# A change to a kernel

A Trainium2 kernel in Tile for eight cores. Each change is traced through the code before it is run; then its result is given, and at the end why.

## The inputs

From the reference program:

~~~python
kernel_name = 'mk_cond_seq_d1_seqx_r4_a1ac83'
~~~

The reference program's inputs, by name, type and shape, before any split over the cores:

~~~text
x: bfloat16 [8, 512, 256]
cond_1024: bfloat16 [8, 256]
L0_cond_ln1_w: bfloat16 [256]
L0_cond_ln1_b: bfloat16 [256]
L0_cond_ln2_w: bfloat16 [256]
L0_cond_ln2_b: bfloat16 [256]
L0_cond_wq: bfloat16 [256, 256]
L0_cond_bq: bfloat16 [256]
L0_cond_wk: bfloat16 [256, 256]
L0_cond_bk: bfloat16 [256]
L0_cond_wv: bfloat16 [256, 256]
L0_cond_bv: bfloat16 [256]
L0_cond_wo: bfloat16 [256, 256]
L0_cond_bo: bfloat16 [256]
L0_cond_wt_attn: bfloat16 [256, 512]
L0_cond_bt_attn: bfloat16 [512]
L0_cond_wt_ffn: bfloat16 [256, 512]
L0_cond_bt_ffn: bfloat16 [512]
L0_cond_w1: bfloat16 [256, 1024]
L0_cond_b1: bfloat16 [1024]
L0_cond_w2: bfloat16 [1024, 256]
L0_cond_b2: bfloat16 [256]
~~~

## The kernel

This version passes the check below.

~~~python
import numpy as np
from contextlib import ExitStack
from concourse import bass, mybir, masks
from concourse.libnrt import PhysicalAddress, logical_to_physical_core_id
from concourse.kernels.custom_comms.operand import get_peer_info
DT = mybir.dt
BF = DT.bfloat16
F32 = DT.float32
AF = mybir.ActivationFunctionType
OP = mybir.AluOpType
AX = mybir.AxisListType
ET = mybir.EngineType
P = "L0_cond_"
EPS = 1e-5
def input_shard_spec():
    return {
        "x": (("core_a", "core_b", "hbm"), None, None),
        "cond_1024": (("core_a", "core_b", "hbm"), None),
    }
def chip_cores(arm):
    base = arm.logical - arm.logical % 8
    return arm.logical % 8, [
        PhysicalAddress.from_phys(logical_to_physical_core_id(base + r, arm.node_id_4), node_id=arm.node_id_4)
        for r in range(8)
    ]
def kernel(tc, ins, outs):
    nc = tc.nc
    out = outs[0]
    W = {k[len(P):]: v for k, v in ins.items() if k.startswith(P)}
    with ExitStack() as es:
        const = es.enter_context(tc.sbuf_pool(name="const", bufs=1))
        work = es.enter_context(tc.sbuf_pool(name="work", bufs=2))
        ppool = es.enter_context(tc.sbuf_pool(name="ppool", bufs=10))
        pS = es.enter_context(tc.psum_pool(name="pS", bufs=2))
        pE = es.enter_context(tc.psum_pool(name="pE", bufs=3))
        pO = es.enter_context(tc.psum_pool(name="pO", bufs=1))
        every = const.tile([128, 8, 4, 256], BF, name="every")
        cc = es.enter_context(tc.collective(replica_groups=[list(range(8))], shared_outs=[every[:]], sems=3))
        def row(ap, n):
            return ap[:].rearrange("(a b) -> a b", b=n)
        def wide(nm, c, d):
            t = const.tile([128, c, d], BF, name="w_" + nm)
            return t, W[nm][:, :].rearrange("(c p) d -> p c d", p=128)
        x = const.tile([128, 4, 256], BF, name="x")
        rows = const.tile([10, 128], BF, name="rows")
        rows2 = const.tile([18, 128], BF, name="rows2")
        qkrows = const.tile([8, 128], BF, name="qkrows")
        brow = const.tile([1, 256], BF, name="brow")
        b2b = const.tile([128, 256], BF, name="b2b")
        rowoff = {}
        for base, lst in ((2, (("ln1_w", 2), ("ln1_b", 2), ("bt_attn", 4))),
                          (10, (("ln2_w", 2), ("ln2_b", 2), ("bt_ffn", 4), ("b1", 8), ("bv", 2)))):
            for nm, k in lst:
                rowoff[nm] = (base, k)
                base += k
        def load_row(eng, nm):
            o, k = rowoff[nm]
            t, o = (rows, o) if o < 10 else (rows2, o - 10)
            eng.dma_start(out=t[o:o + k, :], in_=row(W[nm], 128))
        def load_qk(eng, i, nm):
            eng.dma_start(
                out=qkrows[4 * i:4 * i + 4, :].rearrange("g (j e) -> g j e", e=32)[:, :, 1:17],
                in_=W[nm][:].rearrange("(g j e) -> g j e", g=4, e=16))
        wta, wta_d = wide("wt_attn", 2, 512)
        w_q, wq_d = wide("wq", 2, 256)
        w_k, wk_d = wide("wk", 2, 256)
        wv, wv_d = wide("wv", 2, 256)
        wo, wo_d = wide("wo", 2, 256)
        wtf, wtf_d = wide("wt_ffn", 2, 512)
        w1, w1_d = wide("w1", 2, 1024)
        w2, w2_d = wide("w2", 8, 256)
        dummy = const.tile([128, 512], BF, name="dummy")
        nc.vector.memset(dummy[:], 0.0)
        nc.vector.memset(qkrows[:], 0.0)
        epsc = const.tile([128, 1], F32, name="epsc")
        nc.vector.memset(epsc[:], EPS)
        xsrc = ins["x"][0, :, :].rearrange("(p t) d -> p t d", t=4)
        nc.sync.dma_start(out=x[:, 0:2, :], in_=xsrc[:, 0:2, :])
        nc.scalar.dma_start(out=x[:, 2:4, :], in_=xsrc[:, 2:4, :])
        load_row(nc.gpsimd, "ln1_w")
        load_row(nc.gpsimd, "ln1_b")
        nc.scalar.dma_start(out=rows[0:2, :], in_=ins["cond_1024"][0, :].rearrange("(a b) -> a b", b=128))
        load_row(nc.gpsimd, "bt_attn")
        nc.sync.dma_start(out=wta[:], in_=wta_d)
        nc.sync.dma_start(out=w_q[:], in_=wq_d)
        nc.sync.dma_start(out=w_k[:], in_=wk_d)
        nc.scalar.preload_act_table_set("natural_log_exp_and_others")
        ident = const.tile([128, 128], BF, name="ident")
        masks.make_identity(nc, ident[:])
        load_qk(nc.gpsimd, 0, "bq")
        load_qk(nc.gpsimd, 1, "bk")
        wqp = const.tile([128, 2, 16, 32], BF, name="wqp")
        wkp = const.tile([128, 2, 16, 32], BF, name="wkp")
        nc.vector.memset(wqp[:], 0.0)
        nc.vector.memset(wkp[:], 0.0)
        ones = const.tile([1, 128], BF, name="ones")
        nc.vector.memset(ones[:], 1.0)
        kadd = const.tile([128, 4], F32, name="kadd")
        nc.gpsimd.memset(kadd[:], 0.0)
        for j in range(4):
            nc.gpsimd.memset(kadd[32 * j:32 * j + 1, :], 1.0)
        for c in range(2):
            nc.gpsimd.tensor_copy(wqp[:, c, :, 1:17], w_q[:, c, :].rearrange("p (h e) -> p h e", e=16))
        for c in range(2):
            nc.gpsimd.tensor_copy(wkp[:, c, :, 1:17], w_k[:, c, :].rearrange("p (h e) -> p h e", e=16))
        nms = []
        for i in range(4):
            t = const.tile([128, 4, 32], BF, name=f"nm{i}")
            nc.gpsimd.memset(t[:], 0.0)
            nms.append(t)
        vaug = const.tile([128, 4, 16, 17], BF, name="vaug")
        nc.gpsimd.memset(vaug[:, :, :, 16:17], 1.0)
        nc.sync.dma_start(out=wv[:], in_=wv_d)
        nc.sync.dma_start(out=wo[:], in_=wo_d)
        nc.sync.dma_start(out=wtf[:], in_=wtf_d)
        for nm in ("bv", "ln2_w", "ln2_b", "bt_ffn", "b1"):
            load_row(nc.sync, nm)
        nc.sync.dma_start(out=brow[:], in_=row(W["bo"], 256))
        nc.sync.dma_start(out=w1[:], in_=w1_d)
        nc.sync.dma_start(out=w2[:], in_=w2_d)
        nc.sync.dma_start(out=b2b[:], in_=W["b2"][:].partition_broadcast(128))
        vec = const.tile([128, 28], F32, name="vec")
        vecb = const.tile([128, 28], BF, name="vecb")
        qkb = const.tile([128, 8], F32, name="qkb")
        def col(nm):
            o, k = rowoff[nm]
            return vec[:, o:o + k]
        def modvec_pe(wt, nm):
            ps = pE.tile([128, 4], F32, name="ps_t" + nm, tag="E")
            for j in range(4):
                for c in range(2):
                    nc.tensor.matmul(ps[:, j:j + 1], wt[:, c, j * 128:(j + 1) * 128], vecb[:, c:c + 1], start=(c == 0), stop=(c == 1))
            return ps
        def modvec_dve(ps, btname, wname, bname, nm):
            u = const.tile([128, 4], F32, name="u" + nm)
            nc.vector.tensor_add(u[:], ps[:], col(btname))
            A = const.tile([128, 2], F32, name="A" + nm)
            B = const.tile([128, 2], F32, name="B" + nm)
            nc.vector.scalar_tensor_tensor(A[:], u[:, 2:4], 1.0, col(wname), op0=OP.add, op1=OP.mult)
            nc.vector.scalar_tensor_tensor(B[:], u[:, 2:4], 1.0, col(bname), op0=OP.add, op1=OP.mult)
            nc.vector.tensor_add(B[:], B[:], u[:, 0:2])
            return A, B
        es.enter_context(tc.manual_schedule(engines={ET.PE, ET.Activation, ET.DVE}))
        OM = pO.tile([128, 512], F32, name="OM")
        def warm(n):
            for _ in range(n):
                S = pS.tile([128, 2, 512], F32, name="S", tag="S")
                nc.tensor.matmul(S[:, 0, :], dummy[:, 0:128], dummy[:], start=True, stop=True)
        z = const.tile([128, 4, 256], BF, name="z")
        st = const.tile([128, 4, 6], F32, name="st1")
        mv = const.tile([128, 4, 2], F32, name="mv1")
        rs = const.tile([128, 4], F32, name="rs1")
        for t in range(4):
            nc.vector.bn_stats(st[:, t, :], x[:, t, :])
        for t in range(4):
            nc.vector.bn_aggr(mv[:, t, :], st[:, t, :])
        nc.scalar.activation(rs[:], mv[:, :, 1], AF.Ln, bias=epsc[:, 0:1])
        nc.scalar.activation(rs[:], rs[:], AF.Exp, scale=-0.5)
        warm(11)
        ps_r = pE.tile([128, 512], BF, name="ps_r", tag="E")
        nc.tensor.transpose(ps_r[:, 0:10], rows[:, :], ident[0:10, 0:10])
        nc.vector.tensor_copy(vecb[:, 0:10], ps_r[:, 0:10])
        nc.vector.tensor_copy(vec[:, 0:10], ps_r[:, 0:10])
        ps1 = modvec_pe(wta, "1")
        A1, B1 = modvec_dve(ps1, "bt_attn", "ln1_w", "ln1_b", "1")
        for t in range(4):
            nc.vector.tensor_scalar(z[:, t, :], x[:, t, :], mv[:, t, 0:1], rs[:, t:t + 1], op0=OP.subtract, op1=OP.mult)
        warm(10)
        ps_q = pE.tile([128, 512], BF, name="ps_q", tag="E")
        nc.tensor.transpose(ps_q[:, 0:8], qkrows[:, :], ident[0:8, 0:8])
        nc.vector.tensor_copy(qkb[:], ps_q[:, 0:8])
        nc.vector.tensor_add(qkb[:, 4:8], qkb[:, 4:8], kadd[:])
        xnT = const.tile([128, 2, 512], BF, name="xnT")
        zT = [pE.tile([128, 512], BF, name=f"zT{c}", tag="E") for c in range(2)]
        for t in range(4):
            for c in range(2):
                nc.tensor.transpose(zT[c][:, t * 128:(t + 1) * 128], z[:, t, c * 128:(c + 1) * 128], ident[:])
        nc.vector.tensor_scalar(xnT[:, 0, :], zT[0][:], A1[:, 0:1], B1[:, 0:1], op0=OP.mult, op1=OP.add)
        nc.scalar.activation(xnT[:, 1, :], zT[1][:], AF.Identity, bias=B1[:, 1:2], scale=A1[:, 1:2])
        qT = [const.tile([128, 512], BF, name=f"qT{i}") for i in range(4)]
        kT = [const.tile([128, 512], BF, name=f"kT{i}") for i in range(4)]
        def proj(which, hg, eng, t0=0, t1=4):
            wp, lst, off = (wqp, qT, 0) if which == "q" else (wkp, kT, 4)
            ts_ = slice(t0 * 128, t1 * 128)
            ps = pE.tile([128, 512], F32, name="ps_qk", tag="E")
            for c in range(2):
                nc.tensor.matmul(ps[:, ts_], wp[:, c, 4 * hg:4 * hg + 4, :].rearrange("p h e -> p (h e)"), xnT[:, c, ts_], start=(c == 0), stop=(c == 1))
            bias = qkb[:, off + hg:off + hg + 1]
            if eng == "v":
                nc.vector.tensor_scalar_add(lst[hg][:, ts_], ps[:, ts_], bias)
            else:
                nc.scalar.activation(lst[hg][:, ts_], ps[:, ts_], AF.Identity, bias=bias)
        def vproj(half):
            ps = pE.tile([128, 2, 256], F32, name="ps_v", tag="E")
            for i in range(2):
                kt = 2 * half + i
                for c in range(2):
                    nc.tensor.matmul(ps[:, i, :], xnT[:, c, kt * 128:(kt + 1) * 128], wv[:, c, :], start=(c == 0), stop=(c == 1))
            nc.scalar.copy(vaug[:, 2 * half:2 * half + 2, :, 0:16], ps[:].rearrange("p k (h e) -> p k h e", e=16))
        proj("q", 0, "v", 0, 1)
        proj("k", 0, "a")
        proj("q", 1, "v", 0, 1)
        proj("k", 1, "a")
        xb = const.tile([128, 4, 256], F32, name="xb")
        L = {}
        def late1():
            ps = pE.tile([128, 512], BF, name="ps_r2", tag="E")
            nc.tensor.transpose(ps[:, 0:18], rows2[:, :], ident[0:18, 0:18])
            nc.scalar.copy(vecb[:, 10:28], ps[:, 0:18])
            nc.scalar.copy(vec[:, 10:28], ps[:, 0:18])
        def late2():
            L["ps"] = modvec_pe(wtf, "2")
        def late3():
            L["AB2"] = modvec_dve(L["ps"], "bt_ffn", "ln2_w", "ln2_b", "2")
        def late4():
            ps = pE.tile([128, 256], F32, name="ps_bo", tag="E")
            o = rowoff["bv"][0]
            for c in range(2):
                nc.tensor.matmul(ps[:], vecb[:, o + c:o + c + 1].to_broadcast([128, 128]), wo[:, c, :], start=(c == 0), stop=False)
            nc.tensor.matmul(ps[:], ones[:, :], brow[:, :], start=False, stop=True)
            bob = const.tile([128, 256], F32, name="bob")
            nc.scalar.copy(bob[:], ps[:])
            for t in range(4):
                nc.gpsimd.tensor_add(xb[:, t, :], bob[:], x[:, t, :])
        x1 = const.tile([128, 4, 256], F32, name="x1")
        x1b = const.tile([128, 4, 256], F32, name="x1b")
        x2T = const.tile([128, 2, 512], BF, name="x2T")
        hT = const.tile([128, 8, 512], BF, name="hT")
        y = const.tile([128, 4, 256], BF, name="y")
        O = OM[:, 0:272].rearrange("p (h e) -> p h e", e=17)
        mT = OM[:, 272:400]
        Pb, Q2 = {}, {}
        def pair(p):
            u = p // 2
            hg = u % 4
            return u // 4, hg, 2 * ((p % 2) ^ (hg // 2))
        def s_pe(p):
            qt, hg, j0 = pair(p)
            S = pS.tile([128, 2, 512], F32, name="S", tag="S")
            for i in range(2):
                r = slice(32 * (j0 + i), 32 * (j0 + i) + 17)
                nc.tensor.matmul(S[:, i, :], qT[hg][r, qt * 128:(qt + 1) * 128], kT[hg][r, :], start=True, stop=True)
            return S
        def s_max(p, S):
            qt, hg, j0 = pair(p)
            nc.vector.tensor_reduce(nms[hg][:, j0:j0 + 2, 0], S[:], axis=AX.X, op=OP.max, negate=True)
        def shift(u):
            qt, hg = u // 4, u % 4
            nc.tensor.matmul(mT, nms[hg][:].rearrange("p j e -> p (j e)"), ident[:], start=True, stop=False)
            nc.tensor.matmul(mT, ident[:], qT[hg][:, qt * 128:(qt + 1) * 128], start=False, stop=True)
            q2 = work.tile([128, 128], BF, name="q2", bufs=4)
            nc.scalar.copy(q2[:], mT)
            Q2[u] = q2
        def scoresT(p):
            qt, hg, j0 = pair(p)
            Es = [pE.tile([128, 4, 128], F32, name="E", tag="E") for i in range(2)]
            for kt in range(4):
                for i in range(2):
                    r = slice(32 * (j0 + i), 32 * (j0 + i) + 17)
                    nc.tensor.matmul(Es[i][:, kt, :], kT[hg][r, kt * 128:(kt + 1) * 128], Q2[p // 2][r, :], start=True, stop=True)
            for i in range(2):
                Pt = ppool.tile([128, 4, 128], BF, name="Pt")
                nc.scalar.activation(Pt[:], Es[i][:], AF.Exp, scale=0.25)
                Pb[(p // 2, j0 + i)] = Pt
        def av(u):
            hg = u % 4
            for j in range(4):
                Pt = Pb[(u, j)]
                h = 4 * hg + j
                for kt in range(4):
                    nc.tensor.matmul(O[:, h, :], Pt[:, kt, :], vaug[:, kt, h, :], start=(kt == 0), stop=(kt == 3))
        T = {}
        def post(qt):
            qs = slice(qt * 128, (qt + 1) * 128)
            def s1():
                rec = work.tile([128, 16], F32, name="rec")
                nc.vector.reciprocal(rec[:], O[:, :, 16])
                on = work.tile([128, 16, 16], BF, name="on")
                nc.vector.tensor_mul(on[:], O[:, :, 0:16], rec[:].unsqueeze(2).to_broadcast([128, 16, 16]))
                T["on"] = on
            def s2():
                ps = pE.tile([128, 2, 128], BF, name="oT_ps", tag="E")
                onf = T["on"][:].rearrange("p h e -> p (h e)")
                for c in range(2):
                    nc.tensor.transpose(ps[:, c, :], onf[:, c * 128:(c + 1) * 128], ident[:])
                oT = work.tile([128, 2, 128], BF, name="oT")
                nc.vector.tensor_copy(oT[:], ps[:])
                T["oT"] = oT
            def s3():
                ps = pE.tile([128, 256], F32, name="w_ps", tag="E")
                for c in range(2):
                    nc.tensor.matmul(ps[:], T["oT"][:, c, :], wo[:, c, :], start=(c == 0), stop=(c == 1))
                nc.vector.tensor_add(x1[:, qt, :], ps[:], xb[:, qt, :])
                st2 = work.tile([128, 6], F32, name="st2")
                mv2 = work.tile([128, 2], F32, name="mv2")
                nc.vector.bn_stats(st2[:], x1[:, qt, :])
                nc.vector.bn_aggr(mv2[:], st2[:])
                rs2 = work.tile([128, 1], F32, name="rs2")
                nc.scalar.activation(rs2[:], mv2[:, 1:2], AF.Ln, bias=epsc[:, 0:1])
                nc.scalar.activation(rs2[:], rs2[:], AF.Exp, scale=-0.5)
                nc.gpsimd.tensor_add(x1b[:, qt, :], x1[:, qt, :], b2b[:])
                T["mv2"], T["rs2"] = mv2, rs2
            def s4():
                z2 = work.tile([128, 256], BF, name="z2")
                nc.vector.tensor_scalar(z2[:], x1[:, qt, :], T["mv2"][:, 0:1], T["rs2"][:, 0:1], op0=OP.subtract, op1=OP.mult)
                T["z2"] = z2
            def s5():
                A2, B2 = L["AB2"]
                ps = pE.tile([128, 2, 128], BF, name="zT2", tag="E")
                for c in range(2):
                    nc.tensor.transpose(ps[:, c, :], T["z2"][:, c * 128:(c + 1) * 128], ident[:])
                for c in range(2):
                    nc.vector.tensor_scalar(x2T[:, c, qs], ps[:, c, :], A2[:, c:c + 1], B2[:, c:c + 1], op0=OP.mult, op1=OP.add)
            return [s1, s2, s3, s4, s5]
        def ffn1(t0, t1, f):
            n = (t1 - t0) * 128
            ts_ = slice(t0 * 128, t1 * 128)
            ps = pE.tile([128, 512], F32, name="h_ps", tag="E")
            for c in range(2):
                nc.tensor.matmul(ps[:, 0:n], w1[:, c, f * 128:(f + 1) * 128], x2T[:, c, ts_], start=(c == 0), stop=(c == 1))
            o = rowoff["b1"][0] + f
            nc.scalar.activation(hT[:, f, ts_], ps[:, 0:n], AF.Gelu, bias=vec[:, o:o + 1])
        def ffn2(t):
            ps = pE.tile([128, 256], F32, name="y_ps", tag="E")
            for f in range(8):
                nc.tensor.matmul(ps[:], hT[:, f, t * 128:(t + 1) * 128], w2[:, f, :], start=(f == 0), stop=(f == 7))
            nc.vector.tensor_add(y[:, t, :], ps[:], x1b[:, t, :])
        outv = out[:, :, :].rearrange("r (p t) d -> p r t d", t=4)
        def ship(i, t0, t1):
            for arm in tc.SwitchCoreId([ET.Pool, ET.SP], n=128):
                rank, pas = chip_cores(arm)
                if rank == 0:
                    if i == 0:
                        cc.wait_entry_barrier(synchronizes=[])
                    nc.sync.dma_start(out=outv[:, 0, t0:t1, :], in_=y[:, t0:t1, :])
                    inc = sum(bin(get_peer_info(pas[r], arm.pa).peer_dma_mask).count("1") for r in range(1, 8))
                    cc.wait_inc(cc.sems[i], inc, acquire=[every[:, :, t0:t1, :]])
                    nc.sync.dma_start(out=outv[:, 1:8, t0:t1, :], in_=every[:, 1:8, t0:t1, :])
                else:
                    p = get_peer_info(arm.pa, pas[0])
                    cc.remote_dma(every[:, rank, t0:t1, :], y[:, t0:t1, :], remote_sem=cc.sems[i],
                                  pid=p.peer_pid, routing_id=p.peer_routing_id, dma_engine_mask=p.peer_dma_mask)
        plan = {}
        def at(t, fn, *a):
            plan.setdefault(t, []).append((fn, a))
        LAG = 4
        NP = 32
        at(1, proj, "k", 2, "a")
        at(2, proj, "q", 2, "a", 0, 1)
        at(3, proj, "k", 3, "a")
        at(4, proj, "q", 3, "a", 0, 1)
        at(5, vproj, 0)
        at(6, vproj, 1)
        at(7, proj, "q", 0, "a", 1, 4)
        at(8, late1)
        at(9, proj, "q", 1, "a", 1, 4)
        at(10, late2)
        at(11, proj, "q", 2, "a", 1, 4)
        at(12, late3)
        at(12, late4)
        at(13, proj, "q", 3, "a", 1, 4)
        for u in range(16):
            at(2 * u + 7, av, u)
        for qt in range(3):
            b = 8 * qt + 6 + 7
            for k, fn in enumerate(post(qt)):
                at(b + 1 + k, fn)
        b = 8 + 6 + 7 + 6
        G = b
        for f in range(8):
            at(b, ffn1, 0, 2, f)
        at(b + 1, ffn2, 0)
        at(b + 2, ffn2, 1)
        at(b + 2, ship, 0, 0, 2)
        for p in range(NP + LAG):
            if p < NP:
                S = s_pe(p)
            if p >= LAG:
                scoresT(p - LAG)
            if p < NP:
                s_max(p, S)
            if p % 2 == 1 and p >= 3 and p // 2 - 1 < 16:
                shift(p // 2 - 1)
            for fn, a in plan.pop(p, []):
                fn(*a)
        for t in sorted(plan):
            for fn, a in plan[t]:
                fn(*a)
        for fn in post(3):
            fn()
        for f in range(8):
            ffn1(2, 3, f)
        for f in range(8):
            ffn1(3, 4, f)
        ffn2(2)
        ship(1, 2, 3)
        ffn2(3)
        ship(2, 3, 4)
~~~

## The check

Each version is built for the chip and then run in the instruction-level simulator with its race detector on. The run must end, and the outputs must be finite and agree with the reference within bounds. A version can fail by a data race, a semaphore race, a deadlock, NaN or inf, wrong values, a read of memory that it has not written, or a refusal by the build. The simulator fills memory that was never written with NaN and refuses most reads of bytes that still belong to an earlier tile. Tile gives a tile its slot at its first write; tiles of one tag take their slots in the order in which the code first writes them, while other ready work may be reordered; a deadlock over slots is found when the kernel is built.

## Change 1, to the kernel above

~~~diff
--- before.py
+++ after.py
@@ -230,10 +230,10 @@
         O = OM[:, 0:272].rearrange("p (h e) -> p h e", e=17)
         mT = OM[:, 272:400]
         Pb, Q2 = {}, {}
+        flip = {}
         def pair(p):
             u = p // 2
-            hg = u % 4
-            return u // 4, hg, 2 * ((p % 2) ^ (hg // 2))
+            return u // 4, u % 4, 2 * ((p % 2) ^ flip[u])
         def s_pe(p):
             qt, hg, j0 = pair(p)
             S = pS.tile([128, 2, 512], F32, name="S", tag="S")
@@ -343,49 +343,57 @@
         plan = {}
         def at(t, fn, *a):
             plan.setdefault(t, []).append((fn, a))
-        LAG = 4
         NP = 32
-        at(1, proj, "k", 2, "a")
-        at(2, proj, "q", 2, "a", 0, 1)
-        at(3, proj, "k", 3, "a")
-        at(4, proj, "q", 3, "a", 0, 1)
-        at(5, vproj, 0)
-        at(6, vproj, 1)
-        at(7, proj, "q", 0, "a", 1, 4)
+        FT = 27
+        NF = 4
+        at(0, proj, "k", 2, "a")
+        at(1, proj, "q", 2, "a", 0, 1)
+        at(2, proj, "k", 3, "a")
+        at(3, proj, "q", 3, "a", 0, 1)
+        at(3, vproj, 0)
+        at(4, vproj, 1)
+        at(6, proj, "q", 0, "a", 1, 4)
         at(8, late1)
-        at(9, proj, "q", 1, "a", 1, 4)
+        at(8, proj, "q", 1, "a", 1, 4)
         at(10, late2)
-        at(11, proj, "q", 2, "a", 1, 4)
+        at(10, proj, "q", 2, "a", 1, 4)
         at(12, late3)
-        at(12, late4)
-        at(13, proj, "q", 3, "a", 1, 4)
+        at(12, proj, "q", 3, "a", 1, 4)
+        at(14, late4)
+        for k in range(8):
+            at(FT + k // 2, ffn1, 0, 2, k)
+        at(FT + NF, ffn2, 0)
+        at(FT + NF + 1, ffn2, 1)
+        at(FT + NF + 1, ship, 0, 0, 2)
+        epos = {}
+        step = 0
+        for e in range(NP):
+            step = max(step, e + 4)
+            while FT <= step < FT + NF:
+                step += 1
+            epos[step] = e
+            step += 1
+        estep = {e: t for t, e in epos.items()}
         for u in range(16):
-            at(2 * u + 7, av, u)
+            at(estep[2 * u + 1] + 2, av, u)
         for qt in range(3):
-            b = 8 * qt + 6 + 7
+            b = estep[8 * qt + 7] + 2
             for k, fn in enumerate(post(qt)):
                 at(b + 1 + k, fn)
-        b = 8 + 6 + 7 + 6
-        G = b
-        for f in range(8):
-            at(b, ffn1, 0, 2, f)
-        at(b + 1, ffn2, 0)
-        at(b + 2, ffn2, 1)
-        at(b + 2, ship, 0, 0, 2)
-        for p in range(NP + LAG):
-            if p < NP:
-                S = s_pe(p)
-            if p >= LAG:
-                scoresT(p - LAG)
-            if p < NP:
-                s_max(p, S)
-            if p % 2 == 1 and p >= 3 and p // 2 - 1 < 16:
-                shift(p // 2 - 1)
-            for fn, a in plan.pop(p, []):
+        for t in range(max(estep.values()) + 3):
+            if t % 2 == 1 and t >= 3 and t // 2 - 1 < 16:
+                shift(t // 2 - 1)
+            if t < NP:
+                if t % 2 == 0:
+                    flip[t // 2] = 1 - pair(epos[t])[2] // 2 if t in epos else 0
+                S = s_pe(t)
+            if t in epos:
+                scoresT(epos[t])
+            if t < NP:
+                s_max(t, S)
+            for fn, a in plan.pop(t, []):
                 fn(*a)
-        for t in sorted(plan):
-            for fn, a in plan[t]:
-                fn(*a)
+        assert not plan, plan.keys()
         for fn in post(3):
             fn()
         for f in range(8):
~~~

### Trace

1. The hunks, in the order of the diff.
 - `flip = {}` is new, and `pair` uses `flip[u]` where it used `hg // 2`. It picks head slices of `nms`, rows of `qT`, `kT` and `Q2`, and the keys of `Pb`.
 - The early `proj`/`vproj` calls move up one or two steps. `late4` moves from 12 to 14 (tag E, `xb`).
 - `ffn1` for tiles 0 and 1 is spread over steps 27 to 30, with `ffn2` and `ship` after it (tag E, `hT`, `y`, `cc.sems[0]`).
 - `epos`/`estep` replace the fixed `LAG` for `scoresT`. `av` and `post` follow `estep` (Pt, `O`).
 - In the loop, `shift` moves to the top of the step (`mT`, q2). The trailing plan loop becomes an assert.

2. The step table by hand. `step = max(step, e + 4)` gives e=0 at 4, e=1 at 5, and so on to e=22 at 26. For e=23 the value is 27, and the while loop carries it to 31. Then e=24 is at 32 and e=31 at 39. The loop is `range(39 + 3)`, steps 0 to 41. Is any planned call left over? The largest key is `av(15)` at `estep[31] + 2` = 41. `post(2)` starts from `estep[23] + 2` = 33 and takes 34 to 38. Every key is reached, so the assert holds.

3. Is `flip[u]` always set before `pair` reads it? At even t, `flip[t // 2]` is assigned before `s_pe(t)`. Its right side calls `pair(epos[t])`, with e = t-4 for t=4..26, so it reads `flip[t // 2 - 2]`, which exists.
 - Values: flip[0]=flip[1]=0, since 0 and 2 are not in `epos`. At t=4, `pair(0)` has j0=0, so flip[2]=1. At t=6, flip[3]=1. At t=8, `pair(4)` has j0=2, so flip[4]=0. The pattern 0,0,1,1 repeats to u=13.
 - t=28 and t=30 are not in `epos`, so flip[14]=flip[15]=0, where the old value was 1. A unit's two pairs still give j0=0 and j0=2 in some order, and `s_max`, `scoresT` and `Pb` all use the same value. Each of the four heads is covered once, so the values are unaffected.

4. Could the new flips put two row tiles into one PSUM bank? `S[:, i, :]` is 512 fp32, a bank for each i; `Es[0]` and `Es[1]` are separate tiles of 4*128 fp32, one bank each. Within a bank all matmuls of a tile use one row range. An S slot reused between `s_pe` tiles has `s_max` between its tenants, and a reused E slot has its ACT or DVE reader. At t=31, S(31) uses j0=2 and `scoresT(23)` has flip[11]=1, so j0=0; the banks differ anyway. The row-tile hazard in the Trainium skill's PSUM page needs two row tiles writing one bank at the same time, which does not occur here.

5. Does `shift` at the top read complete `nms`? At odd t it handles u = t//2-1, whose pairs are t-3 and t-2. For t=3, u=0 has pairs 0 and 1, written by `s_max` in iterations 0 and 1. For t=33, u=15 has pairs 30 and 31. The next writer of the same `nms[hg]` is unit u+4 at step 2u+8, after the read at 2u+3. `scoresT(2u)` is no earlier than 2u+4, so `Q2[u]` exists.

6. q2 has four slots, and shifts go on during the gap. At t=27, 29 and 31 units 12, 13 and 14 are made while unit 11 still awaits `scoresT(23)` at 31. That is four live tiles: 11, 12, 13, 14. Unit 14 needs unit 10's slot, last read by `scoresT(21)` at 25. Unit 15 at t=33 needs a slot freed by `scoresT(23)` at 31, earlier on PE. No cycle arises.

7. Pt has ten slots. In the regular part, `av(u)` at 2u+7 follows `scoresT(2u+3)` in that same step, so units u and u+1 hold 8. Across the gap, e=22 holds 2 after `av(10)` at 27. Then e=23, 24 and 25 at 31 to 33 bring it to 8 before `av(11)` at 33. The end repeats this. Eight never exceeds ten.

8. Do `av` and `post` still keep `O` intact? `av(3)` is at 13, `s1` of qt 0 at 14 and `av(4)` at 15. For qt 1: 21, 22, 23. For qt 2: `av(11)` 33, `s1` 34, `av(12)` at `estep[25] + 2` = 35. `av(15)` is at 41, and `post(3)` follows the loop. `s1` always lies between. `mT` shares the bank, and `start=True` clears its written bits, but each group in `shift` and `av` is issued whole before another opens, and PE writes land in issue order. Tile orders the ACT and DVE reads against PE writes on that bank.

9. Do the moved projections arrive in time?
 - k2 at 0 and q2 at 1 precede S(4). k3 at 2 and q3 at 3 precede S(6).
 - Columns 128:512 of q0 at 6 precede S(8); q1 at 8 precedes S(10); q2 at 10 precedes S(12); q3 at 12 precedes S(14).
 - `vproj` at 3 and 4 precedes `av(0)` at 7.

10. Can tag E, with three slots, lock up? `late2` at 10 holds one tile until `late3` at 12. In between come one `proj` tile and four E tiles, five in all, just as in the old order. They can share the other two slots, because the `proj` activation precedes the exps on ACT and every exp's input comes from earlier PE work. This relies on allocation from free slots, the language's stated behaviour. A fixed rotation would also have locked the old order, where the fourth tile from `late2` was likewise written before S(12). `late3` follows `s_max(12)` on DVE; S(12) itself needs no E slot, and the E tiles ahead of it on PE share the other two slots. Closed.

11. Late data. `late1` at 8 writes `vecb` and `vec` 10:28, before `late2`, `late4` and `ffn1`. `late4` at 14 fills `xb`, first read by `s3` of qt 0 at 16. `AB2` from 12 is read by `s5` at 18.

12. FFN. `x2T` columns 0:256 are written by `s5` at 18 and 26; `ffn1` runs at 27 to 30, two f per step, f=0..7 all covered. `ffn2(0)` is at 31 and `ffn2(1)` at 32, with `ship(0,0,2)` after it in the list. `x1b` for tiles 0 and 1 was written at 16 and 24. The shipping code, its counts and its three semaphores are unchanged. Gelu and Exp already alternated; a table load before each switch is placed by the compiler.

13. No new shape, operand type or pool size appears, so legality and space stand. The riskiest access is `Q2[15]` reusing unit 11's slot after the four-step gap; `scoresT(epos[t])` at t=31, two steps before `shift(15)`, closes it. No fault was found, and the forecast is that the version passes.

Verdict before the run: it passes the check (chance of passing: 93 in 100).

### Result

The version passed the check.

## Why change 1 passed

A near version read memory that it had not written, or went out of bounds:

~~~text
concourse.bass_interp.WorkerFailure: Worker process crashed during simulation: 1 (exit code 1), 2 (exit code 1), 3 (exit code 1), 4 (exit code 1), 5 (exit code 1), 6 (exit code 1), 7 (exit code 1), 8 (exit code 1)
Worker 1 raised RuntimeError: Attempt to read data for sbuf tensor x2T_320 (id: 55) accessed memory that's partially uninitialized
(The other workers' errors are in this exception's `raised`, and on stderr.)
~~~

From that version to this one:

~~~diff
--- before.py
+++ after.py
@@ -345,5 +345,5 @@
             plan.setdefault(t, []).append((fn, a))
         NP = 32
-        FT = 8 + 6 + 7 + 5
+        FT = 27
         NF = 4
         at(0, proj, "k", 2, "a")
~~~

The place that decided it is the first `ffn1` call after the second query tile's `post`. `estep[15]` is 19, so `b = estep[8 * qt + 7] + 2` gives 21 for `qt` = 1. `at(b + 1 + k, fn)` then puts `s1` to `s5` at steps 22 to 26. `s5` writes `x2T[:, c, qs]`, columns 128:256. `ffn1(0, 2, f)` reads columns 0:256. With `FT = 27` its first calls come at step 27, one step after that write, so the read is traced after its producer and the dependency exists.

The near version had `FT = 8 + 6 + 7 + 5`, which is 26. `at(FT + k // 2, ffn1, 0, 2, k)` is registered before the loop over `post`, and `plan.setdefault(t, []).append((fn, a))` keeps that order. At step 26 `ffn1` for f = 0 and 1 therefore ran before `s5` of `qt` 1. Columns 0:128 had been written at step 18, but 128:256 had not, which fits the message's `x2T_320` being "partially uninitialized". The deciding rule is that Tile draws dependencies from the accesses traced so far: a read placed ahead of its producer in the traced order gets no wait on it. The message confirms the tensor and that part of what was read had not been written; the columns follow from the code.

On a chip. No chip run of this version is shown, and a pass in the simulator leaves that open.

The trace in hindsight. The forecast was right. Step 12 decided it: `s5` at 18 and 26, `ffn1` at 27 to 30, which recounts correctly. Step 13 ranked `Q2[15]` as the riskiest access; its previous reader is two steps earlier, while `x2T` has a margin of one step and is where the near version broke. Step 10 rested on slots being taken from a free pool rather than in fixed rotation; the pass settles that no slot deadlock arises for this order. The pass also settles, for the simulator, that the slots of steps 6 and 7 suffice and that the `O`/`mT` sharing of step 8 is sound.

To carry over. When a static step plan moves a consumer, compute the step of its last producer, and for equal steps compare the order of the `at` registrations, because a read emitted ahead of its write gets no dependency on it.
